# A change to a kernel

A Trainium2 kernel in raw Bass. Each change is traced through the code before it is run; then its result is given, and at the end why.

## The inputs

From the reference program:

~~~python
kernel_name = 'mk_decoder_postln_d1_seqx_r4_e58c83'
~~~

The reference program's inputs, by name, type and shape:

~~~text
x: float32 [4, 512, 512]
ctx_2048: float32 [4, 1601, 512]
mask_BxS2_bk0: bool [4, 1601]
L0_attn_Wq: float32 [512, 512]
L0_attn_Wk: float32 [512, 512]
L0_attn_Wv: float32 [512, 512]
L0_attn_Wo: float32 [512, 512]
L0_ffn_gate_w: float32 [16, 512]
L0_ffn_expert_bias: float32 [16]
L0_ffn_w_gate: float32 [16, 256, 512]
L0_ffn_w_up: float32 [16, 256, 512]
L0_ffn_w_down: float32 [16, 512, 256]
L0_ffn_sw_gate: float32 [256, 512]
L0_ffn_sw_up: float32 [256, 512]
L0_ffn_sw_down: float32 [512, 256]
~~~

## The kernel

This version passes the check below. Parts that the changes do not touch are left out, as marked.

~~~python
from contextlib import ExitStack
import numpy as np
import concourse.bass as bass
from concourse import mybir
F32 = mybir.dt.float32
F32R = mybir.dt.float32r
BF16 = mybir.dt.bfloat16
U8 = mybir.dt.uint8
U32 = mybir.dt.uint32
I32 = mybir.dt.int32
ALU = mybir.AluOpType
ACT = mybir.ActivationFunctionType
AX = mybir.AxisListType.X
P = 128
B, T, D = 4, 512, 512
NH, HD = 16, 32
M = 1601
E, I, TOPK = 16, 256, 4
EPS = 1e-5
MASKED = -1e30
TT = T // P
NT = B * TT
DC = D // P
IC = I // P
HG = NH * HD // P
GH = NH // HG
QK = 2 * GH * HD
GW = QK + GH * HD
# ... lines 29 to 33 left out
WE = 2 * DC * I + IC * D
# ... lines 35 to 37 left out
def self_attention(nc, sem, rows, xT, x, wqkvT, woT, rope, gather_x1):
    with ExitStack() as ctx:
        def sb(name, shape, dt=F32):
            return ctx.enter_context(nc.sbuf_tensor(name, shape, dt))
        x_raw = sb("x_raw", [P, DC, T])
        x_sp = sb("x_sp", [P, 2, DC, T], F32R)
        wqkv = sb("wqkv", [P, 2, DC, HG * GW], F32R)
        wo = sb("wo", [P, 2, HG, D], F32R)
        cos_t = sb("cos_t", [P, TT, GW - QK])
        sin_t = sb("sin_t", [P, TT, GW - QK])
# ... lines 48 to 53 left out
        p_t = sb("p_t", [P, GH, TT * (TT + 1) // 2 * P])
# ... lines 55 to 57 left out
        o_sp = sb("o_sp", [P, 2, HG, T], F32R)
# ... lines 59 to 61 left out
        mask_qk = sb("mask_qk", [P, P], BF16)
        mask_kq = sb("mask_kq", [P, P], BF16)
        ones = sb("ones", [P, HD])
        proj_ps = ctx.enter_context(nc.psum_tensor("proj_ps", [P, 4, 512], F32))
# ... lines 66 to 73 stand in the diff
        projected, roped = sem("projected"), sem("roped")
        v_copied = sem("v_copied")
        q_hi, q_lo, k_hi, k_lo = sem("q_hi"), sem("q_lo"), sem("k_hi"), sem("k_lo")
        turned, q_stacked, k_stacked = sem("turned"), sem("q_stacked"), sem("k_stacked")
        scored, maxed, max_hi, max_lo = sem("scored"), sem("maxed"), sem("max_hi"), sem("max_lo")
        max_turned = sem("max_turned")
        max_stacked_a, max_stacked_v = sem("max_stacked_a"), sem("max_stacked_v")
        scored_t, exped, summed = sem("scored_t"), sem("exped"), sem("summed")
        den_inv, o_scaled, o_hi, o_lo = sem("den_inv"), sem("o_scaled"), sem("o_hi"), sem("o_lo")
        out_proj, res_added = sem("out_proj"), sem("res_added")
# ... lines 84 to 133 stand in the diff
                nc.gpsimd.memset(ident_b[:, :], 1.0).then_inc(const_pool, 1)
                nc.gpsimd.memset(mask_qk[:, :], 0.0).then_inc(const_pool, 1)
                nc.gpsimd.memset(mask_kq[:, :], 0.0).then_inc(const_pool, 1)
                nc.gpsimd.memset(ones[:, :], 1.0).then_inc(const_pool, 1)
                pool.wait_ge(const_pool, 5)
                for m in (ident_f, ident_b):
                    nc.gpsimd.affine_select(out=m[:, :], in_=m[:, :], compare_op=ALU.is_equal, fill=0.0,
                                            base=0, pattern=[[-1, P]], channel_multiplier=1).then_inc(const_pool, 1)
                nc.gpsimd.affine_select(out=mask_qk[:, :], in_=mask_qk[:, :], compare_op=ALU.is_ge, fill=MASKED,
# ... lines 143 to 152 stand in the diff
                    nc.gpsimd.tensor_tensor(lo, src, hi.bitcast(F32), ALU.subtract).then_inc(q_lo, 1)
                def lo_out(g, hg):
                    pool.wait_ge(o_hi, g + 1)
                    nc.gpsimd.tensor_tensor(o_sp[:, 1, hg, :], o_f[:, :], o_sp[:, 0, hg, :].bitcast(F32),
# ... lines 157 to 182 stand in the diff
                    src, two_hi, _, _ = split_places(0)
                    nc.scalar.activation(two_hi, twice(src), ACT.Copy).then_inc(q_hi, 1)
                def hi_out(g, hg):
                    act.wait_ge(o_scaled, g + 1)
                    if hg == 0:
                        act.wait_ge(out_proj, g)
                    nc.scalar.activation(o_sp[:, 0, hg, :], o_f[:, :], ACT.Copy).then_inc(o_hi, 1)
                def group(b, hg, first, last):
                    g = b * HG + hg
                    act.wait_ge(scored_t, g * GH * TT)
                    for h in range(GH):
# ... lines 194 to 201 stand in the diff
                                             ACT.Copy).then_inc(max_stacked_a, 1)
                    act.wait_ge(summed, g)
                    for kc in range(TT):
                        w = T - kc * P
                        for h in range(GH):
                            n = kc * GH + h
                            act.wait_ge(scored_t, g * GH * TT + n + 1)
# ... lines 209 to 242 stand in the diff
                        nc.vector.tensor_tensor(qk_cos[:, s, :, :], proj_ps[:, :, part], cos_t[:, :, :],
                                                ALU.mult).then_inc(roped, 1)
                        swapped = proj_ps[:, :, part].rearrange("p t (n two) -> p t n two", two=2)[:, :, :, ::-1]
                        nc.vector.tensor_tensor(qk_sin[:, s, :, :].rearrange("p t (n two) -> p t n two", two=2),
                                                swapped, sin_t[:, :, :].rearrange("p t (n two) -> p t n two", two=2),
                                                ALU.mult).then_inc(roped, 1)
                        dve.wait_ge(roped, g * 6 + 3 * s + 2)
                        nc.vector.tensor_tensor(qk_cos[:, s, :, :], qk_cos[:, s, :, :], qk_sin[:, s, :, :],
                                                ALU.add).then_inc(roped, 1)
                    dve.wait_ge(roped, g * 6 + 6)
# ... lines 253 to 258 stand in the diff
                inv_t = qk_sin[:, 1, 0, 0:T // HD]
                def invert_sums(g, part):
                    if part == 0:
                        dve.wait_ge(summed, g + 1)
                        nc.vector.transpose(sums_t, den_ps[:, :].rearrange("p (n j) -> p n j", j=HD)
                                            ).then_inc(den_inv, 1)
                    elif part == 1:
                        dve.wait_ge(den_inv, g * 3 + 1)
                        nc.vector.reciprocal(inv_t, sums_t[:, :, 0]).then_inc(den_inv, 1)
                    elif part == 2:
                        dve.wait_ge(o_lo, g)
                        dve.wait_ge(den_inv, g * 3 + 2)
                        nc.vector.transpose(o_f[:, :].rearrange("p (n j) -> p n j", j=HD),
                                            inv_t.unsqueeze(2).broadcast_to([P, T // HD, HD])).then_inc(den_inv, 1)
                def finish_out(g):
# ... lines 274 to 279 stand in the diff
                        nc.vector.tensor_tensor(row, (o_ps, den_ps)[tt % 2][:, :], row, ALU.add
                                                ).then_inc(res_added, 1)
                        dve.wait_ge(res_added, b * TT + tt + 1)
                        gather_x1(b * TT + tt)
                def group(b, hg, first, last):
                    g = b * HG + hg
                    dve.wait_ge(scored_t, g * GH * TT)
                    for h in range(GH):
                        dve.wait_ge(turned, g * 2 * GH + 2 * h + 2)
                        nc.vector.tensor_copy(k_st[0:3 * HD, h, :], proj_ps[0:3 * HD, (2 * h + 1) % 4, :]
                                              ).then_inc(k_stacked, 1)
                    for qt in range(TT):
                        for h in range(GH):
# ... lines 293 to 298 left out
                            if n % 2 == 1 and n < 2 * GH and not first:
                                if n // 2 < 3:
                                    invert_sums(g - 1, n // 2)
                                elif n // 2 == 3:
                                    finish_out(g - 1)
# ... lines 304 to 308 left out
                    nc.vector.scalar_tensor_tensor(neg_max[:, :, :, 1], row_max[:, :, :], -1.0,
                                                   neg_max[:, :, :, 0].bitcast(F32), ALU.mult, ALU.subtract
                                                   ).then_inc(max_lo, 1)
                    if hg == 0 and not first:
                        add_residual(b - 1)
                    dve.wait_ge(max_turned, g + 1)
                    for h in range(1, GH, 2):
                        nc.vector.tensor_copy(q_st[3 * HD:P, h, :], den_ps[32 * h:32 * h + 32, :]
# ... lines 317 to 336 stand in the diff
                                              start=(c == 0 and n == 0), stop=(c == DC - 1 and n == 2))
                        if c == DC - 1 and n == 2:
# ... lines 339 to 344 stand in the diff
                        for c in range(HG):
                            for n, (os, ws) in enumerate(PASSES):
                                mm = nc.tensor.matmul((o_ps, den_ps)[tt % 2][:, :], o_sp[:, os, c, tt * P:(tt + 1) * P],
                                                      wo[:, ws, c, :], start=(c == 0 and n == 0),
                                                      stop=(c == HG - 1 and n == 2))
                        mm.then_inc(out_proj, 1)
                def scores(g, qt, half):
                    w = (qt + 1) * P
                    for h in range(2 * half, 2 * half + 2):
                        n = qt * GH + h
                        if qt == 0:
                            pe.wait_ge(q_stacked, g * GH + h + 1)
                            pe.wait_ge(k_stacked, g * GH + h + 1)
# ... lines 358 to 380 left out
                def values(g, hg, kc):
                    pe.wait_ge(exped, g * GH * TT + (kc + 1) * GH)
                    for h in range(GH):
                        nc.tensor.matmul(o_ps[h * HD:(h + 1) * HD, kc * P:T], v[:, hg % 2, kc, h * HD:(h + 1) * HD],
                                         p_t[:, h, p_at[kc]:p_at[kc] + T - kc * P],
                                         start=(kc == 0), stop=(kc == TT - 1))
                def weight_sums(g, kc):
                    for h in range(GH):
                        mm = nc.tensor.matmul(den_ps[h * HD:(h + 1) * HD, kc * P:T], ones[:, :],
                                              p_t[:, h, p_at[kc]:p_at[kc] + T - kc * P],
                                              start=(kc == 0), stop=(kc == TT - 1))
                    return mm
                def group(b, hg, first, last):
                    g = b * HG + hg
                    pe.wait_ge(q_lo, g + 1)
                    pe.wait_ge(roped, g * 6 + 5)
                    pe.wait_ge(v_copied, g + 1)
                    for n in range(2 * GH):
# ... lines 399 to 401 left out
                        if n >= 4:
                            pe.wait_ge(k_stacked if s else q_stacked, g * GH + h - 1)
                        for tt in range(TT):
                            mm = nc.tensor.transpose(proj_ps[0:3 * HD, n % 4, tt * P:(tt + 1) * P].bitcast(F32R),
# ... lines 406 to 424 stand in the diff
                    pe.wait_ge(o_scaled, g)
                    for qt in range(TT):
                        mm = nc.tensor.transpose(den_ps[:, qt * P:(qt + 1) * P].bitcast(F32R),
# ... lines 428 to 438 stand in the diff
                        values(g, hg, kc - 1)
                        scores_t(g, kc, 1)
                        weight_sums(g, kc - 1)
# ... lines 442 to 451 stand in the diff
    eps = ctx.enter_context(nc.sbuf_tensor(name + "_eps", [P, 1], F32))
    rstd = ctx.enter_context(nc.sbuf_tensor(name + "_rstd", [P, NT], F32))
    half_v = ctx.enter_context(nc.sbuf_tensor(name + "_half_v", [P, NT], F32))
    eps_set, gathered, aggregated = sem(name + "_eps_set"), sem(name + "_gathered"), sem(name + "_aggregated")
    rooted, inverted, normed = sem(name + "_rooted"), sem(name + "_inverted"), sem(name + "_normed")
    shifted = sem(name + "_shifted") if by_scalar else None
    def gather(t):
        nc.vector.bn_stats(stats[:, t, :], rows[:, t, :]).then_inc(gathered, 1)
# ... lines 460 to 465 left out
    def root(act, b):
        mine = slice(b * TT, b * TT + TT)
# ... lines 468 to 470 left out
    def normalise(dve, b):
        mine = slice(b * TT, b * TT + TT)
# ... lines 473 to 488 left out
        for t in range(b * TT, b * TT + TT):
            nc.vector.tensor_scalar(rows[:, t, :], rows[:, t, :], mean_var[:, t, 0:1], rstd[:, t:t + 1],
                                    ALU.subtract, ALU.mult).then_inc(normed, 1)
    def root_and_scale(act, b):
        root(act, b)
        act.wait_ge(shifted, b + 1)
        for t in range(b * TT, b * TT + TT):
            nc.scalar.activation(rows[:, t, :], rows[:, t, :], ACT.Identity, bias=half_v[:, t:t + 1],
                                 scale=rstd[:, t:t + 1]).then_inc(normed, 1)
    return gather, aggregate, root_and_scale if by_scalar else root, normalise, normed
def cross_attention(nc, sem, rows, x1_norm, ctxT, ctx_rows, mask, gather_x2):
    with ExitStack() as ctx:
        def sb(name, shape, dt=F32):
            return ctx.enter_context(nc.sbuf_tensor(name, shape, dt))
        _, aggregate, root, normalise, normed = x1_norm
# ... lines 504 to 506 left out
        cr = sb("cr", [P, 2, MC, D], F32R)
# ... lines 508 to 521 left out
        raw_in = [sem(f"c_raw_in{slot}") for slot in range(RING)]
# ... lines 523 to 530 left out
        SCALE = float(D) ** -0.5
        GR = M // D
        row_groups = [(c, min(c + GR, MC - 1)) for c in range(0, MC - 1, GR)] + [(MC - 1, MC)]
        LOADS = DC + len(row_groups)
        TG = [(c, min(c + 4, MC)) for c in range(0, MC, 4)]
        NG = len(TG)
        assert LOADS % RING == 0 and NG == 4 and LOADS == DC + 5 and TT == DC
        LATE_NORMS = {1: 2, TT + 1: 3}
        turns = [("x", t) for t in range(TT)]
        for t in range(NT):
            turns += [("w", t, i) for i in range(NG)]
# ... lines 542 to 544 left out
        def places(n):
# ... lines 546 to 549 left out
            return (raw[0:k, n % RING, 0:(c1 - c0) * D],
# ... lines 551 to 555 left out
        def turned_place(what):
            bank = turn_ps[:, place_in_turns[what] % 2, :]
            if what[0] == "x":
                cols = slice(what[1] % TT * P, (what[1] % TT + 1) * P)
# ... lines 560 to 564 left out
        with nc.Block() as block:
            @block.sync
            def _(sp):
                def load(b, n):
                    dst = places(n)[0]
                    if n < DC:
                        sp.dma_start(dst, ctxT[b, :, n, :]).then_inc(raw_in[n % RING], 16)
                    elif n < LOADS - 1:
                        c0, c1 = row_groups[n - DC]
                        sp.dma_start(dst.rearrange("p (c d) -> p c d", d=D),
# ... lines 575 to 585 left out
                for b in range(1, B):
# ... lines 587 to 593 left out
            def _(pool):
# ... lines 595 to 601 left out
                def set_bias(b):
# ... lines 603 to 605 left out
                    nc.gpsimd.tensor_scalar(mask_bias[:, b % 2, :], mask_u8[:, :], 1.0, -MASKED, ALU.subtract,
                                            ALU.mult).then_inc(bias_set, 1)
                set_bias(0)
                for b in range(1, B):
                    set_bias(b)
            @block.scalar
            def _(act):
                def hi_context(b, n):
# ... lines 614 to 618 left out
                    src, hi, _ = places(n)
                    nc.scalar.activation(hi, src, ACT.Copy).then_inc(raw_hi, 1)
                def hi_turned(what):
# ... lines 622 to 624 left out
                    elif what[1] >= TT:
                        act.wait_ge(scored, what[1] - TT + 1)
                    src, hi, _ = turned_place(what)
                    nc.scalar.activation(hi, src, ACT.Copy).then_inc(hi_done, 1)
                def exponentials(n):
                    qt = n % TT
                    act.wait_ge(maxed, n * 2 + 2)
                    if n >= 1:
                        act.wait_ge(turned, place_in_turns["w", n - 1, NG - 1] + 1)
# ... lines 634 to 636 left out
                def tile(n):
# ... lines 638 to 653 left out
                    if qt == TT - 2 and b + 1 < B:
# ... lines 655 to 657 left out
                    if qt == TT - 2 and b + 1 < B:
# ... lines 659 to 667 left out
                for b in range(1, B):
# ... lines 669 to 673 left out
            def _(dve):
                def lo_context(b, n):
                    src, hi, lo = places(n)
                    dve.wait_ge(raw_hi, b * LOADS + n + 1)
                    nc.vector.tensor_tensor(lo, src, hi.bitcast(F32), ALU.subtract).then_inc(raw_lo, 1)
                def lo_turned(what):
                    dve.wait_ge(hi_done, place_in_turns[what] + 1)
                    src, hi, lo = turned_place(what)
                    nc.vector.tensor_tensor(lo, src, hi.bitcast(F32), ALU.subtract).then_inc(lo_done, 1)
# ... lines 683 to 710 left out
                def write(n):
                    dve.wait_ge(inverted, n * 3 + 3)
                    dve.wait_ge(read_out, n + 1)
                    row = rows[:, n, :]
# ... lines 715 to 718 left out
                def tile(n):
# ... lines 720 to 740 left out
                    if qt == TT - 3 and b + 1 < B:
                        find_any(b + 1)
                    if qt == TT - 2 and b + 1 < B:
# ... lines 744 to 762 left out
                for b in range(1, B):
# ... lines 764 to 770 left out
            def _(pe):
                def turn(what):
# ... lines 773 to 775 left out
                    if what[0] == "x":
                        t = what[1]
                        pe.wait_ge(normed, t + 1)
                        for c in range(DC):
                            mm = nc.tensor.transpose(turn_ps[:, k % 2, c * P:(c + 1) * P],
                                                     rows[:, t, c * P:(c + 1) * P], ident[:, :])
# ... lines 782 to 815 left out
                def read(n, first, last):
# ... lines 817 to 819 left out
                    for c in range(first, last):
# ... lines 821 to 827 left out
                    if last == MC:
# ... lines 829 to 839 left out
                for i, (c0, c1) in enumerate(TG):
                    read(NT - 1, c0, c1)
                    if i + 2 < NG:
                        turn(("w", NT - 1, i + 2))
def route(nc, sem, rows, x2_norm, gate_wT, expert_bias, x2_rows, plan, load_shared, hi_shared):
    slot_of, weight_of, token_at, expert_at = plan
    _, x2_aggregate, x2_root, x2_normalise, x2_normed = x2_norm
    with ExitStack() as ctx:
        def sb(name, shape, dt=F32):
            return ctx.enter_context(nc.sbuf_tensor(name, shape, dt))
        MARKS = 4
        N_TILES = T * B // SLOTS
# ... lines 852 to 867 left out
        assert 2 ** 4 == E
        scan = sb("scan", [P, 2, E // 2 + E])
        place = sb("place", [P, NT, E])
# ... lines 871 to 881 left out
        earlier = sb("earlier", [P, P], BF16)
# ... lines 883 to 900 left out
        with nc.Block() as block:
            @block.sync
            def _(sp):
# ... lines 904 to 907 left out
                for b in range(B):
                    sp.wait_ge(x2_normed, b * TT + TT)
                    sp.dma_start(x2_rows[b * T:(b + 1) * T, :].rearrange("(t p) d -> p t d", p=P),
                                 rows[:, b * TT:(b + 1) * TT, :]).then_inc(x2_out, 16)
                sp.wait_ge(x2_out, B * 16)
            @block.gpsimd
            def _(pool):
# ... lines 915 to 928 left out
            def _(act):
                for b in range(B):
                    x2_root(act, b)
                act.wait_ge(gate_in, 32)
                nc.scalar.activation(gw_sp[:, 0, :, :], gw[:, :, :], ACT.Copy).then_inc(gw_hi, 1)
                def hi_x2(b):
                    if b >= 2:
                        act.wait_ge(logits, b - 1)
                    for c in range(DC):
                        act.wait_ge(turned, b * DC + c + 1)
                        nc.scalar.activation(x2_t[:, b % 2, 0, c, :], turn_ps[:, c, :], ACT.Copy).then_inc(x2_hi, 1)
                hi_x2(0)
                for b in range(B):
                    if b + 1 < B:
# ... lines 943 to 946 left out
                    nc.scalar.activation(logits_t[:, :], logit_ps[:, :], ACT.Copy).then_inc(logits_out, 1)
# ... lines 948 to 952 left out
                for t in range(NT):
# ... lines 954 to 956 left out
                    nc.scalar.activation(col_hot[:, t % MARKS, :, :], col_one[:, t % MARKS, :, :], ACT.Copy,
                                         scale=token_id[:, t:t + 1]).then_inc(col_set, 1)
                act.wait_ge(placed, NT)
                nc.scalar.activation(token_at[:, :], token_ps[:, 0:2 * TILES], ACT.Copy)
            @block.vector
            def _(dve):
# ... lines 963 to 966 left out
                def choose():
                    dve.wait_ge(scored, B)
# ... lines 969 to 990 left out
                    assert n_step[0] == N_COUNTED
# ... lines 992 to 1004 left out
                def lay_out():
# ... lines 1006 to 1027 left out
                    stepped(nc.vector.scalar_tensor_tensor(place[:, :, :],
# ... lines 1029 to 1033 left out
                    for j in range(TOPK):
                        stepped(nc.vector.tensor_tensor(picked[:, j, :, :], hit[:, j, :, :], place[:, :, :], ALU.mult))
# ... lines 1036 to 1055 left out
                for b in range(B):
# ... lines 1057 to 1059 left out
                nc.vector.tensor_tensor(gw_sp[:, 1, :, :], gw[:, :, :], gw_sp[:, 0, :, :].bitcast(F32),
                                        ALU.subtract).then_inc(gw_lo, 1)
                for b in range(B):
                    if b + 1 < B:
                        x2_normalise(dve, b + 1)
                    for c in range(DC):
                        dve.wait_ge(x2_hi, b * DC + c + 1)
                        nc.vector.tensor_tensor(x2_t[:, b % 2, 1, c, :], turn_ps[:, c, :],
                                                x2_t[:, b % 2, 0, c, :].bitcast(F32), ALU.subtract).then_inc(x2_lo, 1)
# ... lines 1069 to 1074 left out
            def _(pe):
                def turn(b, c):
# ... lines 1077 to 1080 left out
                    for t in range(TT):
                        mm = nc.tensor.transpose(turn_ps[:, c, t * P:(t + 1) * P],
                                                 rows[:, b * TT + t, c * P:(c + 1) * P], ident[:, :])
# ... lines 1084 to 1124 left out
                for b in range(B):
                    for c in range(DC):
                        logit(b, c)
                        if b + 1 < B:
# ... lines 1129 to 1133 left out
def routed_experts(nc, sem, w_experts, x2_rows, y_rows, plan, lo_shared):
    _, _, token_at, expert_at = plan
    with ExitStack() as ctx:
        def sb(name, shape, dt=F32):
            return ctx.enter_context(nc.sbuf_tensor(name, shape, dt))
        HALVES = SLOTS // P
        GATE, UP, DOWN = range(3)
        PART = WE // 3
        assert PART == DC * I == IC * D
        w_raw = sb("e_w_raw", [P, 2, 3, PART])
        w_sp = sb("e_w_sp", [P, 2, 3, 2, PART], F32R)
        index = sb("e_index", [P, 2, HALVES], U32)
        x_g = sb("e_x_g", [P, 2, HALVES, D])
# ... lines 1147 to 1150 left out
        y = sb("e_y", [P, 2, HALVES, D])
# ... lines 1152 to 1155 left out
        down_ps = ctx.enter_context(nc.psum_tensor("e_down_ps", [P, HALVES, D], F32))
        consts = sem("e_consts")
        w_in = [[sem(f"e_w_in{part}{par}") for par in range(2)] for part in range(3)]
        x_in = [[sem(f"e_x_in{half}{par}") for par in range(2)] for half in range(HALVES)]
        w_hi = [sem(f"e_w_hi{part}") for part in range(3)]
        w_lo = [sem(f"e_w_lo{part}") for part in range(3)]
        indexed, x_turned, x_hi, x_lo = sem("e_indexed"), sem("e_x_turned"), sem("e_x_hi"), sem("e_x_lo")
# ... lines 1163 to 1167 left out
        def steps(step, eng):
# ... lines 1169 to 1171 left out
            with eng.Fori(0, pairs) as pair:
# ... lines 1173 to 1176 left out
        def exists(m):
            return not isinstance(m, int) or 0 <= m < TILES
        def past(m, k):
            return not isinstance(m, int) or m >= k
        def times(m, par):
            return m - par + 2
        with nc.Block() as block:
            @block.sync
            def _(sp):
                def load(m, par, part, expert):
                    if past(m, 2):
                        sp.wait_ge(w_lo[part], m - 1)
                        sp.wait_ge(consts, 2)
                    sp.dma_start(w_raw[:, par, part, :],
                                 w_experts[bass.ds(expert, 1), :, part * PART:(part + 1) * PART]
                                 .rearrange("o p n -> p (o n)")).then_inc(w_in[part][par], 16)
                def which(m):
                    return sp.value_load(expert_at[0:1, bass.ds(m, 1)] if not isinstance(m, int)
# ... lines 1195 to 1214 left out
            def _(pool):
# ... lines 1216 to 1219 left out
                def step(n, par):
                    m, par = n + 3, 1 - par
                    if exists(m):
                        ready = m + 1 if isinstance(m, int) else pool.to_reg(m + 1)
                        pool.wait_ge(consts, 2)
                        pool.wait_ge(indexed, ready)
                        for half in range(HALVES):
# ... lines 1227 to 1229 left out
                            ).then_inc(x_in[half][par], 16)
                steps(step, pool)
            @block.scalar
            def _(act):
                def hi_w(m, par, part):
                    act.wait_ge(w_in[part][par], times(m, par) * 8)
                    if past(m, 2):
                        act.wait_ge(down_done if part == DOWN else up_done, m - 1 if part != DOWN else (m - 1) * HALVES)
                    nc.scalar.activation(w_sp[:, par, part, 0, :], w_raw[:, par, part, :], ACT.Copy
                                         ).then_inc(w_hi[part], 1)
                def step(n, par):
# ... lines 1241 to 1250 left out
                    if exists(n + 2):
                        m = n + 2
                        for i in range(2):
# ... lines 1254 to 1256 left out
                            nc.scalar.activation(x_t[:, par, 0, i * DC // 2:(i + 1) * DC // 2, :], turn_ps[:, i, :, :],
                                                 ACT.Copy).then_inc(x_hi, 1)
                    if exists(n + 1):
# ... lines 1260 to 1264 left out
                        nc.scalar.activation(h_sp[:, 1 - par, 0, :, :], h_f[:, 1 - par, :, :], ACT.Copy
                                             ).then_inc(h_hi, 1)
                    if exists(n):
# ... lines 1268 to 1270 left out
                        nc.scalar.activation(y[:, par, 0, :], down_ps[:, 0, :], ACT.Copy).then_inc(y_first, 1)
                steps(step, act)
            @block.vector
            def _(dve):
                def lo_w(m, par, part):
                    dve.wait_ge(w_hi[part], m + 1)
                    nc.vector.tensor_tensor(w_sp[:, par, part, 1, :], w_raw[:, par, part, :],
                                            w_sp[:, par, part, 0, :].bitcast(F32), ALU.subtract
                                            ).then_inc(w_lo[part], 1)
                def step(n, par):
                    if exists(n + 3):
                        m = n + 3
                        if past(m, 2):
                            for half in range(HALVES):
                                dve.wait_ge(x_in[half][1 - par], times(m, 1 - par) * 8 - 16)
# ... lines 1286 to 1290 left out
                    if exists(n + 2):
                        lo_w(n + 2, par, GATE)
                        lo_w(n + 2, par, UP)
                        for i in range(2):
                            dve.wait_ge(x_hi, (n + 2) * 2 + i + 1)
                            some = slice(i * DC // 2, (i + 1) * DC // 2)
                            nc.vector.tensor_tensor(x_t[:, par, 1, some, :], turn_ps[:, i, :, :],
                                                    x_t[:, par, 0, some, :].bitcast(F32), ALU.subtract
                                                    ).then_inc(x_lo, 1)
# ... lines 1300 to 1320 left out
            def _(pe):
                def front(m, par, part):
                    ps, free, done = ((gate_ps, silu_done, gate_done), (up_ps, h_done, up_done))[part]
                    pe.wait_ge(x_lo, m * 2 + 2)
                    pe.wait_ge(w_lo[part], m + 1)
                    if past(m, 2):
                        pe.wait_ge(free, m - 1)
                    for i in range(IC):
                        for c in range(DC):
                            at = c * I + i * P
# ... lines 1331 to 1335 left out
                def turn(m, par):
                    for half in range(HALVES):
                        pe.wait_ge(x_in[half][par], times(m, par) * 8)
                    for c in range(DC):
                        i = c // (DC // 2)
                        if c % (DC // 2) == 0 and past(m, 1):
                            pe.wait_ge(x_lo, (m - 1) * 2 + i + 1)
# ... lines 1343 to 1347 left out
                def back(m, par):
                    pe.wait_ge(h_lo, m + 1)
                    pe.wait_ge(w_lo[DOWN], m + 1)
# ... lines 1351 to 1371 left out
def combine(nc, sem, rows, w_sp, y_rows, plan, out):
    slot_of, weight_of, _, _ = plan
    with ExitStack() as ctx:
        def sb(name, shape, dt=F32):
            return ctx.enter_context(nc.sbuf_tensor(name, shape, dt))
        gather, aggregate, root, normalise, normed = layer_norm(nc, sem, ctx, rows, "norm3", by_scalar=True)
        RING = 4
        PART = WE // 3
# ... lines 1380 to 1395 left out
        y_in = [sem(f"y_in{slot}") for slot in range(RING)]
        added, stored = sem("y_added"), sem("f_stored")
        with nc.Block() as block:
            @block.sync
            def _(sp):
# ... lines 1401 to 1404 left out
                sp.wait_ge(stored, B * 16)
            @block.gpsimd
            def _(pool):
# ... lines 1408 to 1421 left out
            def _(act):
# ... lines 1423 to 1427 left out
                def front(b):
# ... lines 1429 to 1435 left out
                    nc.scalar.activation(h_sp[:, b % 2, 0, :, :], h_f[:, :, :], ACT.Copy).then_inc(h_hi, 1)
# ... lines 1437 to 1449 left out
            def _(dve):
# ... lines 1451 to 1455 left out
                def front(b):
# ... lines 1457 to 1462 left out
                    nc.vector.tensor_tensor(h_sp[:, b % 2, 1, :, :], h_f[:, :, :],
                                            h_sp[:, b % 2, 0, :, :].bitcast(F32), ALU.subtract).then_inc(h_lo, 1)
# ... lines 1465 to 1517 left out
            def _(pe):
# ... lines 1519 to 1526 left out
                def front(b):
                    pe.wait_ge(x2_lo, b * DC + DC)
                    for part, ps, start_at, free, done in ((0, gate_ps, 0, silu_done, gate_done),
# ... lines 1530 to 1535 left out
                        for i in range(IC):
                            for c in range(DC):
                                at = start_at + c * I + i * P
# ... lines 1539 to 1543 left out
                def back(b, next_x2=None):
                    pe.wait_ge(h_lo, b + 1)
                    for tt in range(TT):
# ... lines 1547 to 1549 left out
                        for i in range(IC):
                            at = 2 * PART + i * D
# ... lines 1552 to 1570 left out
def experts(nc, sem, rows, x2_norm, w_experts, gate_wT, expert_bias, out):
    with ExitStack() as ctx:
        slot_of = ctx.enter_context(nc.sbuf_tensor("slot_of", [P, TOPK, NT], U32))
        weight_of = ctx.enter_context(nc.sbuf_tensor("weight_of", [P, TOPK, NT], F32))
        token_at = ctx.enter_context(nc.sbuf_tensor("token_at", [P, 2 * TILES], F32))
        expert_at = ctx.enter_context(nc.sbuf_tensor("expert_at", [1, TILES], I32))
# ... lines 1577 to 1582 left out
        def hi_shared(act):
            act.wait_ge(shared_in, 16)
            nc.scalar.activation(shared_sp[:, 0, :], shared_raw[:, :], ACT.Copy).then_inc(shared_hi, 1)
        def lo_shared(dve):
            dve.wait_ge(shared_hi, 1)
            nc.vector.tensor_tensor(shared_sp[:, 1, :], shared_raw[:, :], shared_sp[:, 0, :].bitcast(F32),
                                    ALU.subtract).then_inc(shared_lo, 1)
        x2_rows = nc.dram_tensor("x2_rows", (NT * P, D), F32, kind="Internal").ap()
        y_rows = nc.dram_tensor("y_rows", (TILES * SLOTS, D), F32, kind="Internal").ap()
        route(nc, sem, rows, x2_norm, gate_wT, expert_bias, x2_rows, plan, load_shared, hi_shared)
        routed_experts(nc, sem, w_experts, x2_rows, y_rows, plan, lo_shared)
        combine(nc, sem, rows, shared_sp, y_rows, plan, out)
def decoder_block(nc, xT, x, ctxT, ctx_rows, mask, wqkvT, woT, rope, w_experts, gate_wT, expert_bias, out):
    with ExitStack() as ctx:
        def sem(name):
            return ctx.enter_context(nc.semaphore(name))
        rows = ctx.enter_context(nc.sbuf_tensor("rows", [P, NT, D], F32))
        x1_norm = layer_norm(nc, sem, ctx, rows, "norm1")
        self_attention(nc, sem, rows, xT, x, wqkvT, woT, rope, x1_norm[0])
        x2_norm = layer_norm(nc, sem, ctx, rows, "norm2")
        cross_attention(nc, sem, rows, x1_norm, ctxT, ctx_rows, mask, x2_norm[0])
        experts(nc, sem, rows, x2_norm, w_experts, gate_wT, expert_bias, out)
# ... lines 1605 to 1644 left out
~~~

## The check

Each version is built for the chip and then run in the instruction-level simulator with its race detector on. The run must end, and the outputs must be finite and agree with the reference within bounds. A version can fail by a data race, a semaphore race, a deadlock, NaN or inf, wrong values, a read of memory that it has not written, or a refusal by the build. The simulator fills memory that was never written with NaN and refuses most reads of bytes that still belong to an earlier tile. The race detector takes semaphore waits and drains, with what follows from them, as order. Queue order serves between TensorE's matmuls and transposes, except in the row-tile case below; on another engine it does not order a compute instruction's write after an earlier compute instruction's read, whatever the distance. It also counts as data races, when nothing orders them, two engines on one PSUM bank and 32-partition quadrant, reads included; two matmuls from different row tiles of one tiling mode into one bank and quadrant; and two Pool instructions in which different Q7 cores both read or both write the same 16 partitions, the cores being counted from each operand's start partition. A wait on an engine's compute instruction covers its earlier compute instructions. Most reads of SBUF or PSUM bytes last written under another tensor's name are refused, padding included.

## Change 1, to the kernel above

~~~diff
--- before.py
+++ after.py
@@ -66,8 +66,8 @@
         score_ps = ctx.enter_context(nc.psum_tensor("score_ps", [P, 2, 512], F32))
         o_ps = ctx.enter_context(nc.psum_tensor("o_ps", [P, 512], F32))
         den_ps = ctx.enter_context(nc.psum_tensor("den_ps", [P, 512], F32))
-        tables_in, x_in, rows_in = sem("tables_in"), sem("x_in"), sem("rows_in")
-        w_in = [sem(f"w_in{slot}") for slot in range(3)]
+        tables_in, x_in, rows_in, wo_in = sem("tables_in"), sem("x_in"), sem("rows_in"), sem("wo_in")
+        chunk_in = [sem(f"chunk_in{c}") for c in range(DC)]
         const_pool, const_ready = sem("const_pool"), sem("const_ready")
         w_hi, w_lo = sem("w_hi"), sem("w_lo")
         x_hi, x_lo = sem("x_hi"), sem("x_lo")
@@ -84,50 +84,42 @@
         NG = B * HG
         assert HG == TT
         p_at = [sum(TT - j for j in range(kc)) * P for kc in range(TT)]
-        W_LOADS = DC + 1
-        w_raw = p_t[:, :, :].rearrange("p h n -> p (h n)")
-        def weight_load(n):
-            slot = n % 3
-            if n < DC:
-                return slot, w_raw[:, slot * HG * GW:(slot + 1) * HG * GW], wqkv[:, 0, n, :], wqkv[:, 1, n, :]
-            assert (slot, n) == (1, DC) and HG * GW + HG * D <= 3 * HG * GW
-            return slot, w_raw[:, HG * GW:HG * GW + HG * D], *(wo[:, part, :, :].rearrange("p g n -> p (g n)")
-                                                               for part in range(2))
+        staged = rows[:, :, :].rearrange("p t d -> p (t d)")
+        assert DC * HG * GW + HG * D == NT * D
+        def w_places(c):
+            return staged[:, c * HG * GW:(c + 1) * HG * GW], wqkv[:, 0, c, :], wqkv[:, 1, c, :]
+        def wo_places():
+            return staged[:, DC * HG * GW:], *(wo[:, part, :, :].rearrange("p g n -> p (g n)") for part in range(2))
+        def x_places(b, i):
+            if b == 0:
+                return x_raw[:, i, :], x_sp[:, 0, i, :], x_sp[:, 1, i, :]
+            some = slice(i * P, (i + 1) * P)
+            return x_raw[:, :, some], x_sp[:, 0, :, some], x_sp[:, 1, :, some]
         def split_places(s):
             stack = qk_sp[:, s, :, :, :, :].rearrange("p t h n d -> p (t h) n d")
             src = qk_cos[:, s, :, :].rearrange("p t (h d) -> p (t h) d", d=HD)
             return src, (stack[:, :, 0:2, :], stack[:, :, 0:3:2, :])[s], stack[:, :, 0, :], stack[:, :, 2 - s, :]
         def twice(src):
             return src.unsqueeze(2).broadcast_to([P, TT * GH, 2, HD])
-        def groups(body, finish):
-            def run(eng):
+        def groups(body):
+            for b in range(B):
                 for hg in range(HG):
-                    body(0, hg, hg == 0, False)
-                with eng.Fori(1, B - 1) as b:
-                    for hg in range(HG):
-                        body(b, hg, False, False)
-                for hg in range(HG):
-                    body(B - 1, hg, False, hg == HG - 1)
-                finish()
-            return run
+                    body(b, hg, b == 0 and hg == 0, b == B - 1 and hg == HG - 1)
         with nc.Block() as block:
             @block.sync
             def _(sp):
-                sp.dma_start(x_raw[:, :, :], xT[0]).then_inc(x_in, 16)
-                for n in range(W_LOADS):
-                    if n == DC:
-                        sp.wait_ge(w_lo, 3)
-                    elif n >= 3:
-                        sp.wait_ge(w_lo, n - 2)
-                    slot, place, _, _ = weight_load(n)
-                    sp.dma_start(place, wqkvT[:, n, :] if n < DC else woT).then_inc(w_in[slot], 16)
-                    if n == 2:
-                        sp.dma_start(cos_t[:, :, :], rope[0]).then_inc(tables_in, 16)
-                        sp.dma_start(sin_t[:, :, :], rope[1]).then_inc(tables_in, 16)
-                sp.dma_start(rows[:, :, :], x).then_inc(rows_in, 16)
-                with sp.Fori(1, B) as b:
-                    sp.wait_ge(x_lo, b)
+                for c in range(DC):
+                    sp.dma_start(x_raw[:, c, :], xT[0, :, c, :]).then_inc(chunk_in[c], 16)
+                    sp.dma_start(w_places(c)[0], wqkvT[:, c, :]).then_inc(chunk_in[c], 16)
+                sp.dma_start(cos_t[:, :, :], rope[0]).then_inc(tables_in, 16)
+                sp.dma_start(sin_t[:, :, :], rope[1]).then_inc(tables_in, 16)
+                sp.dma_start(wo_places()[0], woT).then_inc(wo_in, 16)
+                for b in range(1, B):
+                    sp.wait_ge(x_lo, b * TT)
                     sp.dma_start(x_raw[:, :, :], xT[b]).then_inc(x_in, 16)
+                    if b == 1:
+                        sp.wait_ge(w_lo, DC + 1)
+                        sp.dma_start(rows[:, :, :], x).then_inc(rows_in, 16)
             @block.gpsimd
             def _(pool):
                 nc.gpsimd.memset(ident_f[:, :], 1.0).then_inc(const_pool, 1)
@@ -143,10 +135,10 @@
                                         base=0, pattern=[[-1, P]], channel_multiplier=1).then_inc(const_pool, 1)
                 nc.gpsimd.affine_select(out=mask_kq[:, :], in_=mask_kq[:, :], compare_op=ALU.is_ge, fill=MASKED,
                                         base=0, pattern=[[1, P]], channel_multiplier=-1).then_inc(const_pool, 1)
-                def lo_x(b):
-                    pool.wait_ge(x_hi, b + 1)
-                    nc.gpsimd.tensor_tensor(x_sp[:, 1, :, :], x_raw[:, :, :], x_sp[:, 0, :, :].bitcast(F32),
-                                            ALU.subtract).then_inc(x_lo, 1)
+                def lo_x(b, i):
+                    pool.wait_ge(x_hi, b * TT + i + 1)
+                    src, hi, lo = x_places(b, i)
+                    nc.gpsimd.tensor_tensor(lo, src, hi.bitcast(F32), ALU.subtract).then_inc(x_lo, 1)
                 def lo_q(g):
                     pool.wait_ge(q_hi, g + 1)
                     src, _, hi, lo = split_places(0)
@@ -157,26 +149,31 @@
                                             ALU.subtract).then_inc(o_lo, 1)
                 def group(b, hg, first, last):
                     g = b * HG + hg
+                    if hg == HG - 1 and not last:
+                        lo_x(b + 1, 2)
+                        lo_x(b + 1, 3)
                     if not first:
                         lo_out(g - 1, (hg - 1) % HG)
+                    if hg == HG - 2 and b < B - 1:
+                        lo_x(b + 1, 0)
+                        lo_x(b + 1, 1)
                     if not last:
                         lo_q(g + 1)
-                    if hg == HG - 2 and not (isinstance(b, int) and b == B - 1):
-                        lo_x(b + 1)
-                lo_x(0)
                 lo_q(0)
-                groups(group, lambda: lo_out(NG - 1, HG - 1))(pool)
+                groups(group)
+                lo_out(NG - 1, HG - 1)
             @block.scalar
             def _(act):
-                def split_x(b):
-                    act.wait_ge(x_in, b * 16 + 16)
-                    act.wait_ge(projected, b * (HG * TT))
-                    nc.scalar.activation(x_sp[:, 0, :, :], x_raw[:, :, :], ACT.Copy).then_inc(x_hi, 1)
-                def keep_v(g, par):
-                    act.wait_ge(projected, g * TT + TT)
-                    if not isinstance(g, int) or g >= 2:
-                        act.wait_ge(summed, g - 1)
-                    nc.scalar.activation(v[:, par, :, :], proj_ps[:, :, QK:GW], ACT.Copy).then_inc(v_copied, 1)
+                def hi_x(b, i):
+                    if b >= 1:
+                        act.wait_ge(x_in, b * 16)
+                        act.wait_ge(projected, (b * HG - 1) * TT + i + 1)
+                    src, hi, _ = x_places(b, i)
+                    nc.scalar.activation(hi, src, ACT.Copy).then_inc(x_hi, 1)
+                def hi_wo():
+                    src, hi, _ = wo_places()
+                    act.wait_ge(wo_in, 16)
+                    nc.scalar.activation(hi, src, ACT.Copy).then_inc(w_hi, 1)
                 def hi_q(g):
                     act.wait_ge(roped, g * 6 + 3)
                     act.wait_ge(turned, g * 2 * GH)
@@ -194,8 +191,14 @@
                         act.wait_ge(turned, g * 2 * GH + 2 * h + 1)
                         nc.scalar.activation(q_st[0:3 * HD, h, :], proj_ps[0:3 * HD, 2 * h % 4, :],
                                              ACT.Copy).then_inc(q_stacked, 1)
+                    if hg == HG - 1 and not last:
+                        hi_x(b + 1, 2)
+                        hi_x(b + 1, 3)
                     if not first:
                         hi_out(g - 1, (hg - 1) % HG)
+                    if hg == HG - 2 and b < B - 1:
+                        hi_x(b + 1, 0)
+                        hi_x(b + 1, 1)
                     act.wait_ge(max_turned, g + 1)
                     for h in range(0, GH, 2):
                         nc.scalar.activation(q_st[3 * HD:P, h, :], den_ps[32 * h:32 * h + 32, :],
@@ -209,34 +212,35 @@
                             nc.scalar.activation(p_t[:, h, p_at[kc]:p_at[kc] + w],
                                                  score_ps[:, n % 2, kc * P:T], ACT.Exp,
                                                  scale=float(HD) ** -0.5).then_inc(exped, 1)
-                            if n == 1 and not last:
-                                keep_v(g + 1, (hg + 1) % 2)
                             if n == 2 * GH + 1 and not last:
                                 hi_q(g + 1)
-                    if hg == HG - 2 and not (isinstance(b, int) and b == B - 1):
-                        split_x(b + 1)
-                split_x(0)
-                for n in range(W_LOADS):
-                    slot, place, hi, _ = weight_load(n)
-                    act.wait_ge(w_in[slot], 16 * (n // 3 + 1))
-                    nc.scalar.activation(hi, place, ACT.Copy).then_inc(w_hi, 1)
-                keep_v(0, 0)
+                    if g == 0:
+                        hi_wo()
+                for c in range(DC):
+                    act.wait_ge(chunk_in[c], 32)
+                    hi_x(0, c)
+                    src, hi, _ = w_places(c)
+                    nc.scalar.activation(hi, src, ACT.Copy).then_inc(w_hi, 1)
                 hi_q(0)
-                act.wait_ge(w_lo, W_LOADS)
-                groups(group, lambda: hi_out(NG - 1, HG - 1))(act)
+                groups(group)
+                hi_out(NG - 1, HG - 1)
             @block.vector
             def _(dve):
                 dve.wait_ge(const_pool, 9)
                 nc.vector.tensor_copy(ident_r[:, :], ident_f[:, :]).then_inc(const_ready, 1)
                 nc.vector.memset(neg_max[:, :, :, :].bitcast(F32), 0.0).then_inc(const_ready, 1)
                 nc.vector.memset(k_st[3 * HD:P, :, :].bitcast(F32), 1.0).then_inc(const_ready, 1)
-                for n in range(W_LOADS):
+                def lo_w(n, places):
                     dve.wait_ge(w_hi, n + 1)
-                    _, place, hi, lo = weight_load(n)
-                    nc.vector.tensor_tensor(lo, place, hi.bitcast(F32), ALU.subtract).then_inc(w_lo, 1)
+                    src, hi, lo = places
+                    nc.vector.tensor_tensor(lo, src, hi.bitcast(F32), ALU.subtract).then_inc(w_lo, 1)
+                for c in range(DC):
+                    dve.wait_ge(x_hi, c + 1)
+                    src, hi, lo = x_places(0, c)
+                    nc.vector.tensor_tensor(lo, src, hi.bitcast(F32), ALU.subtract).then_inc(x_lo, 1)
+                    lo_w(c, w_places(c))
                 def rotate(g):
                     dve.wait_ge(projected, g * TT + TT)
-                    dve.wait_ge(v_copied, g + 1)
                     dve.wait_ge(q_lo, g)
                     for s in range(2):
                         part = slice(s * QK // 2, (s + 1) * QK // 2)
@@ -253,6 +257,9 @@
                     dve.wait_ge(turned, g * 2 * GH)
                     src, two_hi, hi, lo = split_places(1)
                     nc.vector.tensor_copy(two_hi, twice(src)).then_inc(k_hi, 1)
+                    if g >= 2:
+                        dve.wait_ge(summed, g - 1)
+                    nc.vector.tensor_copy(v[:, g % 2, :, :], proj_ps[:, :, QK:GW]).then_inc(v_copied, 1)
                     dve.wait_ge(k_hi, g + 1)
                     nc.vector.tensor_tensor(lo, src, hi.bitcast(F32), ALU.subtract).then_inc(k_lo, 1)
                 sums_t = qk_sin[:, 0, :, :].rearrange("p t (n j) -> p (t n) j", j=HD)
@@ -274,6 +281,7 @@
                     dve.wait_ge(den_inv, g * 3 + 3)
                     nc.vector.tensor_tensor(o_f[:, :], o_ps[:, :], o_f[:, :], ALU.mult).then_inc(o_scaled, 1)
                 def add_residual(b):
+                    dve.wait_ge(rows_in, 16)
                     for tt in range(TT):
                         dve.wait_ge(out_proj, b * TT + tt + 1)
                         row = rows[:, b * TT + tt, :]
@@ -317,20 +325,28 @@
                                               ).then_inc(max_stacked_v, 1)
                     if not last:
                         rotate(g + 1)
-                def finish():
-                    for part in range(3):
-                        invert_sums(NG - 1, part)
-                    finish_out(NG - 1)
-                    add_residual(B - 1)
+                    if g == 0:
+                        lo_w(DC, wo_places())
                 dve.wait_ge(tables_in, 32)
                 rotate(0)
-                dve.wait_ge(rows_in, 16)
-                groups(group, finish)(dve)
+                groups(group)
+                for part in range(3):
+                    invert_sums(NG - 1, part)
+                finish_out(NG - 1)
+                add_residual(B - 1)
             @block.tensor
             def _(pe):
                 products = [(tt, c, n) for tt in range(TT) for c in range(DC) for n in range(3)]
+                by_column = [(tt, c, n) for c in range(DC) for tt in range(TT) for n in range(3)]
                 def project(g, hg, start, stop):
-                    for tt, c, n in products[start:stop]:
+                    for tt, c, n in (products if g >= 1 else by_column)[start:stop]:
+                        if g == 0 and tt == 0 and n == 0:
+                            pe.wait_ge(x_lo, c + 1)
+                            pe.wait_ge(w_lo, c + 1)
+                        elif g >= 1 and c == 0 and n == 0:
+                            pe.wait_ge((q_stacked, k_stacked)[tt % 2], g * GH - 1 + tt // 2)
+                            if hg == 0:
+                                pe.wait_ge(x_lo, g // HG * TT + tt + 1)
                         xs, ws = PASSES[n]
                         mm = nc.tensor.matmul(proj_ps[:, tt, 0:GW], x_sp[:, xs, c, tt * P:(tt + 1) * P],
                                               wqkv[:, ws, c, hg * GW:(hg + 1) * GW],
@@ -339,6 +355,8 @@
                             mm.then_inc(projected, 1)
                 def project_out(b):
                     pe.wait_ge(o_lo, b * HG + HG)
+                    if b == 0:
+                        pe.wait_ge(w_lo, DC + 1)
                     for tt in range(TT):
                         if tt >= 2:
                             pe.wait_ge(res_added, b * TT + tt - 1)
@@ -406,19 +424,16 @@
                                                      qk_sp[:, s, tt, h, :, :].rearrange("p n d -> p (n d)"),
                                                      ident_r[:, :])
                         mm.then_inc(turned, 1)
-                    if hg == HG - 1 and not last:
-                        pe.wait_ge(x_lo, b + 2)
                     STEP = 5
                     for n in range(2 * TT):
                         scores(g, n // 2, n % 2)
-                        if n == 1 and not last:
-                            pe.wait_ge(q_stacked, g * GH + GH)
-                            pe.wait_ge(k_stacked, g * GH + GH)
-                        if n >= 1 and not last:
-                            project(g + 1, (hg + 1) % HG, (n - 1) * STEP, n * STEP)
+                        if not last:
+                            project(g + 1, (hg + 1) % HG, n * STEP, (n + 1) * STEP)
                     if hg == 0 and not first:
                         project_out(b - 1)
-                    at = (2 * TT - 1) * STEP
+                    at = 2 * TT * STEP
+                    if not last:
+                        project(g + 1, (hg + 1) % HG, at, at + 4)
                     pe.wait_ge(max_lo, g + 1)
                     if hg == 0 and not first:
                         pe.wait_ge(res_added, b * TT)
@@ -428,11 +443,9 @@
                                                  neg_max[:, qt, :, :].rearrange("p h n -> p (h n)"), ident_r[:, :])
                     mm.then_inc(max_turned, 1)
                     if not last:
-                        project(g + 1, (hg + 1) % HG, at, at + 7)
+                        project(g + 1, (hg + 1) % HG, at + 4, len(products))
                     pe.wait_ge(maxed, g * GH * TT + GH * TT)
                     scores_t(g, 0, 0)
-                    if not last:
-                        project(g + 1, (hg + 1) % HG, at + 7, len(products))
                     scores_t(g, 0, 1)
                     for kc in range(1, TT):
                         scores_t(g, kc, 0)
@@ -442,10 +455,9 @@
                     values(g, hg, TT - 1)
                     weight_sums(g, TT - 1).then_inc(summed, 1)
                 pe.wait_ge(const_ready, 3)
-                pe.wait_ge(w_lo, W_LOADS)
-                pe.wait_ge(x_lo, 1)
                 project(0, 0, 0, len(products))
-                groups(group, lambda: project_out(B - 1))(pe)
+                groups(group)
+                project_out(B - 1)
 def layer_norm(nc, sem, ctx, rows, name, by_scalar=False):
     stats = ctx.enter_context(nc.sbuf_tensor(name + "_stats", [P, NT, 6], F32))
     mean_var = ctx.enter_context(nc.sbuf_tensor(name + "_mean_var", [P, NT, 2], F32))
~~~

### Trace

1. The diff in order.
 - Semaphores: `w_in[3]` goes; `wo_in` and `chunk_in[0..3]` come.
 - Weight staging moves from `p_t` to `rows` (`staged`). `x_places` splits x by chunk for b=0 and by token tile afterwards. `groups` unrolls in Python.
 - SP: per-chunk loads; `rows` loaded at b=1.
 - Pool: `lo_x(b, i)` in quarters, for b>=1 only.
 - Scalar: `hi_x`, `hi_wo`; `keep_v` and the `w_lo` wait go.
 - Vector: splits x chunks of batch 0 and the weights, copies `v` in `rotate`, runs `lo_w(DC, ...)` after group 0, and waits `rows_in` in `add_residual`.
 - Tensor: `by_column` for group 0, waits inside `project`, slices shifted one step earlier, and a `w_lo` wait in `project_out`.

2. Shapes. HG=4, GW=384, DC=4, NT·D=8192. The chunks take 4·1536=6144 columns and `wo` takes 4·512=2048, sum 8192, so the assert holds. Chunk 3 ends at 6144, where `staged[:, DC * HG * GW:]` starts. `xT[0, :, c, :]` is a [P, T] slice, the size of `x_raw[:, c, :]`. Two semaphores are added net, and no SBUF.

3. Could `x` land in `rows` while staged weights are still read? SP has `sp.wait_ge(w_lo, DC + 1)`, that is 5. The fifth increment is `lo_w(DC, ...)`, which waited `w_hi` 5, so every Scalar read and every Vector read of `staged` is finished. The first use of the real rows is `add_residual`, behind `dve.wait_ge(rows_in, 16)`. Ordered on both sides.

4. First loads. Both DMAs of chunk c raise `chunk_in[c]`, and Scalar waits 32, the full total, so no partial sum can meet it. Scalar then writes x hi (`x_hi` c+1) and weight hi (`w_hi` c+1). Vector waits those and writes the lows, raising `x_lo` c+1 and `w_lo` c+1. PE under `by_column` waits both at tt=0, n=0 of each c. Each tt has its own 2 KiB bank of `proj_ps`, so the four interleaved accumulations do not clear each other; the Trainium skill's PSUM page limits a `first_mm` clear to its own bank. `projected` rises in tt order at c=3, n=2, reaching 4.

5. `x_lo` is now raised by Vector (4 times) and Pool (12 times). Can they mix? Pool's first `lo_x(1, 0)` waits `x_hi` 5. That needs `hi_x(1, 0)`, which waits `x_in` 16, and SP starts that DMA after `sp.wait_ge(x_lo, b * TT)` = 4. All Vector increments therefore precede Pool's. SP's later values are 8 and 12, each a full batch. No ambiguity.

6. Overwriting `x_sp` while PE reads. `hi_x(1, 0)` waits `projected` (4-1)·4+1=13: group 3, tile 0. That is the last group of batch 0 reading token columns 0..127. Tiles 1, 2, 3 wait 14, 15, 16. Pool's low write waits `x_hi` and inherits the order. Older reads of hi by Vector or Pool are covered by `x_in`, since SP waited the whole previous batch's `x_lo`. For b=3, tile 3: (12-1)·4+4=48, the end of group 11. Correct.

7. Reading the new x. For hg==0 PE waits `x_lo` `g // HG * TT + tt + 1`: g=4, tt=0 gives 5 and tt=3 gives 8; g=12, tt=3 gives 16. Pool raises quarters 0, 1 in hg=2 and 2, 3 in hg=3, in that order.

8. `proj_ps` reuse by the earlier projection. Transpose n=2h+s sits in bank n%4. Bank 0 is last read by the q copy of h=2, bank 1 by k h=2, bank 2 by q h=3, bank 3 by k h=3. For next group 1 the waits are `g * GH - 1 + tt // 2`: q 3, k 3, q 4, k 4. These are exactly those readers. A copy still running sits in a different bank from the matmul, so the bank rule is kept.

9. Slices: n=0..7 cover products 0..40, then 40..44, then 44..48. All 48 occur once. Tiles start at 0, 12, 24, 36, so their waits fall in n=0, 2, 4, 7.

10. Cycle question in group 2: Scalar waits `projected` 13 and 14 before `max_turned`. PE reaches products 12 and 24 by n=4, needing stacked copies that Scalar and Vector issued earlier and Vector's maxima. `hi_out(1)` ahead of it needs `o_scaled` 2, given by Vector at its n=7, fed by PE scores. No loop. In group 3 PE at n=4 waits `x_lo` 7. Pool does `lo_x(1, 2)` first in that group; Scalar does `hi_x(1, 2)` right after the q copies, with `projected` 15 already reached in PE group 2. `lo_q(3)` ahead on Pool needs `hi_q(3)` from Scalar's group 2. It advances.

11. End of group 0: Vector's `lo_w(DC, ...)` follows `rotate(1)` and waits `w_hi` 5. Scalar gives it after its exponentials and `hi_q(1)`, whose `roped` 9 comes from that same earlier `rotate(1)`. SP holds only the `rows` load on it, plus later x loads. `project_out(0)` waits `w_lo` 5 in group 4, long satisfied. No cycle.

12. `v` on Vector. Removing `dve.wait_ge(v_copied, g + 1)` drops the separation from Scalar's read, but that read is gone, and Scalar's q copies of the previous group precede `projected` through PE's `q_stacked` waits. `v[:, g % 2]` is overwritten after `summed` g-1, which covers values of group g-2; 4 is even, so hg%2 equals g%2. PE waits `v_copied` g+1 before transposing into `proj_ps`. A PSUM read by Vector is legal.

13. Other waits that left: Scalar's `w_lo` wait guarded weights in `p_t`, no longer used so. Is `p_t` fully written? Exp fills T-kc·P columns per kc and h, exactly what `values` reads. The `k_lo` wait before transposes lies in lines left out (399 to 401), unchanged. The final `project_out(3)` follows `lo_out(NG - 1, ...)` and `finish_out`, and `add_residual(3)` closes it.

14. Forecast: no fault survives. The riskiest new access is Scalar rewriting a quarter of `x_sp` while PE still projects other tiles; `act.wait_ge(projected, (b * HG - 1) * TT + i + 1)` closes it. What doubt remains lies in the lines left out. The version is expected to pass.

Verdict before the run: it passes the check (chance of passing: 88 in 100).

### Result

The version passed the check. It also gave the right result on a Trainium2 chip.

## Why change 1 passed

A near version failed with a data race:

~~~text
PsumBankConflict: PSUM bank conflict (core 0): DVE READ(proj_ps) and the earlier Activation READ(proj_ps) both use PSUM bank 0, partitions 0-31, and nothing orders them: the earlier instruction is Activation instruction #9 and engine DVE is only synchronized with Activation instructions through #8.
Prior Instruction I-190 : ACT Activation wait:S[projected]>=4 out=[dt.float32@v_set:[[1024, 128], [1, 512]]] in=[dt.float32@proj_ps_set+256:[[2048, 128], [512, 4], [1, 128]], 0, 1, 0] func=ActivationFunctionType.Copy  update:S[v_copied]++1
[cut]
~~~

From that version to this one:

~~~diff
--- before.py
+++ after.py
@@ -175,9 +175,4 @@
                     act.wait_ge(wo_in, 16)
                     nc.scalar.activation(hi, src, ACT.Copy).then_inc(w_hi, 1)
-                def keep_v(g, par):
-                    act.wait_ge(projected, g * TT + TT)
-                    if g >= 2:
-                        act.wait_ge(summed, g - 1)
-                    nc.scalar.activation(v[:, par, :, :], proj_ps[:, :, QK:GW], ACT.Copy).then_inc(v_copied, 1)
                 def hi_q(g):
                     act.wait_ge(roped, g * 6 + 3)
@@ -218,6 +213,4 @@
                                                  score_ps[:, n % 2, kc * P:T], ACT.Exp,
                                                  scale=float(HD) ** -0.5).then_inc(exped, 1)
-                            if n == GH + 1 and not last:
-                                keep_v(g + 1, (hg + 1) % 2)
                             if n == 2 * GH + 1 and not last:
                                 hi_q(g + 1)
@@ -229,5 +222,4 @@
                     src, hi, _ = w_places(c)
                     nc.scalar.activation(hi, src, ACT.Copy).then_inc(w_hi, 1)
-                keep_v(0, 0)
                 hi_q(0)
                 groups(group)
@@ -266,4 +258,7 @@
                     src, two_hi, hi, lo = split_places(1)
                     nc.vector.tensor_copy(two_hi, twice(src)).then_inc(k_hi, 1)
+                    if g >= 2:
+                        dve.wait_ge(summed, g - 1)
+                    nc.vector.tensor_copy(v[:, g % 2, :, :], proj_ps[:, :, QK:GW]).then_inc(v_copied, 1)
                     dve.wait_ge(k_hi, g + 1)
                     nc.vector.tensor_tensor(lo, src, hi.bitcast(F32), ALU.subtract).then_inc(k_lo, 1)
~~~

The easiest place to break was the copy of `proj_ps[:, :, QK:GW]` into `v`. `rotate` no longer has `dve.wait_ge(v_copied, g + 1)`, which in the kernel before the change kept Vector's reads of `proj_ps` after Scalar's `keep_v` read.

The passing version also removes `keep_v`. `rotate` issues `nc.vector.tensor_copy(v[:, g % 2, :, :], proj_ps[:, :, QK:GW])` itself, so all readers of the new projection sit on one engine. PE overwrites the banks only after `pe.wait_ge(v_copied, g + 1)`.

The near version still ran `keep_v(0, 0)` on Scalar. The message's I-190 waits `projected` >= 4, reads at offset 256 (QK) and increments `v_copied`: that call. Vector was synchronized only through Activation #8, while I-190 is #9. The diff adds no Vector wait on `v_copied`. The other access is a Vector read of `proj_ps` in bank 0, likely the first multiply of `rotate(0)`; the cut text does not name its instruction.

The deciding rule is in the message and in the Trainium skill's PSUM page: two engines may not access one bank and quadrant at once, reads against reads and disjoint columns included. That page measured the collision on trn2. The near version on a chip: not run.

The trace in hindsight. Step 12 decided it: "that read is gone" is true, since the diff removes `keep_v`, Scalar's only read of a projection (its q copies read the transposes that PE writes into those banks later), and the near version fails exactly where that read remains. The step did not state that two reads of one bank collide, although the case turns on that rule. Step 14 ranked the `x_sp` quarter as the riskiest access; its wait values 13 to 16 and 48 recount correctly. Recounted as well: 48 products, `x_lo` 5 to 8 and 16, `w_lo` 5. Step 13 rested the `k_lo` wait on left-out lines 399 to 401; the pass settles that doubt for the checker, and the chip run gave the right result.

To carry over. When a change removes a wait between two engines' reads of one PSUM bank and quadrant, check that one of those reads has moved to the other engine or is ordered by another wait, because on trn2 reads against reads in one bank and quadrant collide even at disjoint columns.
